# A change to a kernel

A Trainium2 kernel in raw Bass for eight cores. Each change is traced through the code before it is run; then its result is given, and at the end why.

## The inputs

From the reference program:

~~~python
kernel_name = 'mk_seq_postln_d2_jaxref_1024_30f440'
~~~

The reference program's inputs, by name, type and shape, before any split over the cores:

~~~text
L0_attn_x: float32 [8, 2048, 1024]
L0_attn_Wi: float32 [128, 1024]
L0_attn_bi: float32 [128]
L0_attn_Ws: float32 [128, 1024]
L0_attn_bs: float32 [128]
L0_attn_Wo: float32 [1024, 128]
L0_attn_bo: float32 [1024]
L0_attn_A: float32 [128, 128]
L0_attn_B: float32 [128, 128]
L0_attn_C: float32 [128, 128]
L0_ffn_gate_w: float32 [8, 1024]
L0_ffn_gate_b: float32 [8]
L0_ffn_w1: float32 [8, 1024, 4096]
L0_ffn_b1: float32 [8, 4096]
L0_ffn_w2: float32 [8, 4096, 1024]
L0_ffn_b2: float32 [8, 1024]
L1_attn_Wk: float32 [1024, 1024]
L1_attn_Wq: float32 [1024, 1024]
L1_attn_Wv: float32 [1024, 1024]
L1_attn_Wu: float32 [1024, 1024]
L1_attn_kln_w: float32 [64]
L1_attn_kln_b: float32 [64]
L1_attn_qln_w: float32 [64]
L1_attn_qln_b: float32 [64]
L1_ffn_W_r: float32 [1024, 1024]
L1_ffn_W_k: float32 [1024, 1024]
L1_ffn_W_v: float32 [1024, 1024]
L1_ffn_mu_r: float32 [1024]
L1_ffn_mu_k: float32 [1024]
~~~

## The kernel

This version passes the check below. Parts that the changes do not touch are left out, as marked.

~~~python
import contextlib
import numpy as np
import concourse.bass as bass
import concourse.mybir as mybir
from concourse.bass_utils import run_bass_kernel_spmd
F32 = mybir.dt.float32
BF16 = mybir.dt.bfloat16
U32 = mybir.dt.uint32
AF = mybir.ActivationFunctionType
ALU = mybir.AluOpType
AX = mybir.AxisListType
T = 2048
D = 1024
NE = 8
CAP = 640
HALF = CAP // 2
XTRA = T - CAP
ROWS = NE * T
MAIN = NE * CAP
NTILE = T // 128
EPS = 1e-5
LIM = 40.0
SEG = 64
NSEG = T // SEG
TOL = 2.0 ** -6
HELD = ("dma_start", "indirect_dma_start", "dma_start_transpose")
ENGS = ("tensor", "scalar", "vector", "sync", "gpsimd")
def build():
    nc = bass.Bass("TRN2", target_bir_lowering=False)
    def din(name, shape, dtype=F32):
        return nc.dram_tensor(name, list(shape), dtype, kind="ExternalInput").ap()
    def scratch(name, shape, dtype):
        return nc.dram_tensor(name, list(shape), dtype, kind="Internal").ap()
# ... lines 34 to 49 left out
    out_d = nc.dram_tensor("out", [T, D], F32, kind="ExternalOutput").ap()
# ... lines 51 to 61 left out
    def place(name, shape, dtype, off):
        per = int(np.prod(shape[1:])) * mybir.dt.size(dtype)
        assert off + per <= 212832, (name, off, per)
        return nc.alloc_sbuf_tensor_at(name, list(shape), dtype, offset=base + off)[:]
# ... lines 66 to 74 left out
    LG = place("LG", [128, NTILE, NE], F32, OM + 2048)
# ... lines 76 to 79 left out
    MX = place("MX", [128, NTILE], F32, OM + 3200)
# ... lines 81 to 95 left out
    OF = OH + 32768
# ... lines 97 to 108 left out
    AT = place("AT", [128, 128], BF16, OY + 6144)
    BT = place("BT", [128, 128], BF16, OY + 6400)
    CN = place("CN", [128, 128], BF16, OY + 6656)
# ... lines 112 to 152 left out
    ps = nc.psum_tensor("ps", [128, 8, 512], F32).__enter__()[:]
# ... lines 154 to 159 left out
    def E(eng, method, *args, w=(), s=None, n=1, **kw):
        need = []
        for tok in w:
            if tok is None:
                continue
            sn, v = tok
            if seen[eng].get(sn, 0) < v:
                seen[eng][sn] = v
                need.append(tok)
        if s is not None:
            s = side[0] + s
            cnt[s] = cnt.get(s, 0) + n
        into[eng].append((method, args, kw, need, s, n))
        return (s, cnt[s]) if s is not None else None
    def DV(method, *args, w=(), **kw):
        return E("vector", method, *args, w=w, s="v", **kw)
    def AC(method, *args, w=(), **kw):
        return E("scalar", method, *args, w=w, s="a", **kw)
    def GP(method, *args, w=(), **kw):
        return E("gpsimd", method, *args, w=w, s="g", **kw)
    def MM(*args, w=(), inc=False, s="p", **kw):
        in_array[0] = None
        return E("tensor", "matmul", *args, w=w, s=(s if inc else None), skip_group_check=True, **kw)
    in_array = [None]
    def hold(name, weights):
        if in_array[0] != name:
            E("tensor", "ldweights", weights)
            in_array[0] = name
    def held(out, weights, rhs, w, s):
        return E("tensor", "held_", out, weights, rhs, w=w, s=s)
    def DMA(eng, sem, out, in_, w=(), **kw):
        return E(eng, "dma_start", out=out, in_=in_, w=w, s=sem, n=16, **kw)
    def V(s):
        return (side[0] + s, cnt.get(side[0] + s, 0))
    @contextlib.contextmanager
    def only_if(flag_ap, tok, name):
        before = tuple((k, v) for k, v in cnt.items() if k[0] != "~")
        kept = {e: dict(seen[e]) for e in ENGS}
        for e in ENGS:
            inner = []
            E(e, "if_", flag_ap, inner, w=(tok,))
            kept[e][tok[0]] = max(kept[e].get(tok[0], 0), tok[1])
            into[e] = inner
        side[0] = "~" + name + "_"
        for e in ENGS:
            E(e, "wait_", w=before)
        yield
        done = tuple((k, v) for k, v in cnt.items() if k.startswith(side[0]))
        for e in ENGS:
            E(e, "wait_", w=done)
            into[e] = ops[e]
            seen[e] = kept[e]
        side[0] = ""
    def chain():
        last = [None]
        def X(eng, method, *args, **kw):
            dma = method in HELD
            last[0] = E(eng, method, *args, w=(last[0],), s="d" + eng[:2] if dma else own[eng], n=16 if dma else 1,
                        **kw)
        return X
# ... lines 220 to 233 left out
    for nt in range(4):
# ... lines 235 to 243 left out
    def in_tile(d, i):
        return d[i * 128:(i + 1) * 128, :]
# ... lines 246 to 264 left out
    def cast_x(nt):
        cast[nt, 0] = DV("tensor_copy", xTb[nt][:, 0:4, :], xTf[nt][:, 0:4, :], w=(t_xf[nt, 0],))
        cast[nt, 2] = GP("tensor_copy", xTb[nt][:, 6:8, :], xTf[nt][:, 6:8, :], w=(t_xf[nt, 1],))
        cast[nt, 1] = DV("tensor_copy", xTb[nt][:, 4:6, :], xTf[nt][:, 4:6, :], w=(t_xf[nt, 1],))
    def xb(nt, k):
        return cast[nt, 0 if k < 4 else 1 if k < 6 else 2]
# ... lines 271 to 276 left out
    def sp_mm(nt, k):
        def f():
            st["sp", nt] = MM(ps[:, 4, :], WsB[:, k, :], xTb[nt][:, k, :], start=(k == 0), stop=(k == 7),
                              w=(t_lw2, xb(nt, k), st.get(("spe", nt - 1))), inc=(k == 7))
        return f
    def sp_ev(nt):
        def f():
            lo = nt * 512
            t0 = DV("tensor_scalar", spf[:, lo:lo + 512], ps[:, 4, :], bs, None, ALU.add,
                    w=(st["sp", nt], t_bib, t_lc))
            st["spe", nt] = DV("tensor_copy", spb[:, lo:lo + 512], spf[:, lo:lo + 512], w=(t0,))
        return f
    def c_mm(S, nt, k, bank, name, free=None):
        def f():
            b = ps[:, bank, :]
            lo = nt * 512
            last = 10 if nt == 0 and name != "c1" else 9
            if k < 8:
                t = MM(b, BWi[:, k, :], xTb[nt][:, k, :], start=(k == 0), stop=False, w=(t_bwi, xb(nt, k), free))
            elif k == 8:
                t = MM(b, BT, bib, start=False, stop=False, w=(t_bib,))
            elif k == 9 and nt == 0:
                t = MM(b[:, NSEG:512], AT, spb[:, 0:512 - NSEG], start=False, stop=True, w=(st["spe", 0], t_lw2),
                       inc=(k == last))
            elif k == 9:
                t = MM(b, AT, spb[:, lo - NSEG:lo + 512 - NSEG], start=False, stop=True, w=(st["spe", nt],), inc=True)
            else:
                t = MM(b[:, 1:NSEG], AT, spb[:, T - NSEG:T - 1], start=False, stop=True, w=(st["spe", 3],), inc=True)
            if k == last:
                S[name, nt] = t
# ... lines 307 to 315 left out
    def load_w1(e, c, w=()):
        t_w1[e, c] = DMA("gpsimd", f"w1{c}", W1[:, c].rearrange("p k h -> p (k h)"), w1_d[e, c], w=w)
    def load_w2(e, c, w=()):
        t_w2[e, c] = DMA("gpsimd", f"w2{c}", W2[:, 2 * c:2 * c + 2].rearrange("p k o -> p (k o)"), w2_d[e, c], w=w)
    def bound():
        for j in range(4):
            op = ALU.max if j % 2 == 0 else ALU.add
            t = DV("tensor_reduce", lns[:, j:j + 1], lnr[:, j * 64:(j + 1) * 64], AX.X, op,
                   apply_absolute_value=True, w=(t_ln,))
        t = DV("scalar_tensor_tensor", lns[:, 4:5], lns[:, 0:1], 8.0, lns[:, 1:2], ALU.mult, ALU.add, w=(t,))
        t = DV("scalar_tensor_tensor", lns[:, 5:6], lns[:, 2:3], 8.0, lns[:, 3:4], ALU.mult, ALU.add, w=(t,))
        t = DV("tensor_tensor", lns[:, 6:7], lns[:, 4:5], lns[:, 5:6], ALU.mult, w=(t,))
        t = DV("tensor_scalar", lns[:, 7:8], lns[:, 6:7], 8.0 * LIM, None, ALU.is_gt, w=(t,))
        st["fl2"] = DV("tensor_copy", flag[0:1, 1:2], lns[:, 7:8], w=(t,))
    def three(dst, src, n, t, shape):
        r = [x[:, 0:n].rearrange("p (c e) -> p c e", e=NE) if shape else x[:, 0:n] for x in g24]
        t = DV("tensor_copy", dst(0), src, w=(t,))
        t = DV("tensor_tensor", r[0], src, dst(0), ALU.subtract, w=(t,))
        t = DV("tensor_copy", dst(1), r[0], w=(t,))
        t = DV("tensor_tensor", r[1], r[0], dst(1), ALU.subtract, w=(t,))
        return DV("tensor_copy", dst(2), r[1], w=(t,))
    def cast_o():
        st["cn"] = DV("tensor_copy", CN, CNf, w=(t_lw3f,))
        st["wo"] = GP("tensor_copy", WoB, WoF, w=(t_lw3f,))
        st["g3"] = three(lambda r: gw3[:, :, r, :], gwT, 64, t_lc, True)
    def woc():
        for j in range(2):
            t = MM(ps[:, 6 + j, :], CN, WoB[:, j * 512:(j + 1) * 512], start=True, stop=True,
                   w=(st["cn"], st["wo"], t_bwi), inc=(j == 1))
        st["woc"] = DV("tensor_copy", WoC, ps[:, 6:8, :], w=(t,))
    def woc_t():
        for c in range(8):
            t = MM(ps[:, 6 + c // 4, (c % 4) * 128:(c % 4 + 1) * 128], WoB[:, c * 128:(c + 1) * 128], CN, start=True,
                   stop=True, w=(st["woc"],), inc=(c == 7))
        st["wct"] = DV("tensor_copy", WoCT, ps[:, 6:8, :], w=(t,))
# ... lines 351 to 364 left out
    def at(t, f):
        sched.setdefault(t, []).append(f)
    def spread(items, t0, t1):
        for j, f in enumerate(items):
            at(t0 + (t1 - t0) * j // len(items), f)
    for nt in range(1, 4):
# ... lines 371 to 389 left out
    def post(S, nx):
        def load_x(i, tok=None):
            S["lx", i] = DMA("sync", f"lt{i % nx}", xt[i % nx], in_tile(x_d, i), w=(tok,))
        def store_x(i):
            S["x1s", i] = DMA("sync", f"sx{i % nx}", in_tile(x1_d, i), xt[i % nx], w=(S["x1", i],))
        def tile_z(i, after, act):
# ... lines 396 to 398 left out
            def mm(j, k):
                def f():
                    if j == 0 and k == 0:
                        S["st", i] = DV("tensor_tensor", stb[:, sl], tanh[:, sl], spf[:, sl], ALU.add,
                                        w=(S["h", i], st["spe", 3]))
                    if k == 0:
                        MM(ps[:, b + j, :], stb[:, sl], WoC[:, j * 512:(j + 1) * 512], start=True, stop=False,
                           w=(S["st", i], st["woc"], S.get(("zf", b)), S["h", 15] if after else None))
                    else:
                        S["zm", i] = MM(ps[:, b + j, :], ones_b[0:3, :], b3[:, j * 512:(j + 1) * 512], start=False,
                                        stop=True, w=(st["b3"], st["b30"], t_cb), inc=(j == 1))
                return f
# ... lines 411 to 424 left out
            def root(t, s):
                t = DV("tensor_scalar", ve[:, i:i + 1], mv[:, i, 1:2], s, EPS, ALU.mult, ALU.add, w=(t,))
                S["rs", i] = GP("tensor_tensor", rs[:, i:i + 1], ve[:, i:i + 1], mhalf[:, 0:1], ALU.pow, w=(t, t_mh))
            if act:
                S["root", i] = lambda: root(S["sq", i], 1.0 / D)
            return [mm(0, 0), mm(0, 1), mm(1, 0), mm(1, 1)], add
        def tile_all(i, act=False):
            mms, add = tile_z(i, True, act)
            for f in mms:
                f()
            add()
        def tile_n(i, act):
            z, o = xt[i % nx], x1b[i % 12]
            sc = S.get(("scg", i // 4 - 3))
            if ("root", i) in S:
                S["root", i]()
            if act:
                t = DV("scalar_tensor_tensor", nmr[:, i:i + 1], mv[:, i, 0:1], -1.0, rs[:, i:i + 1], ALU.mult,
                       ALU.mult, w=(S["rs", i],))
                S["x1b", i] = AC("activation", o, z, AF.Identity, bias=nmr[:, i:i + 1], scale=rs[:, i:i + 1],
                                 w=(t, sc))
                S["x1", i] = AC("activation", z, z, AF.Identity, bias=nmr[:, i:i + 1], scale=rs[:, i:i + 1],
                                w=(S["x1b", i],))
            else:
                S["x1", i] = DV("tensor_scalar", z, z, mv[:, i, 0:1], rs[:, i:i + 1], ALU.subtract, ALU.mult,
                                w=(S["rs", i],))
                S["x1b", i] = DV("tensor_copy", o, z, w=(S["x1", i], sc))
            store_x(i)
            if i + nx < NTILE:
                S["lx", i + nx] = DMA("sync", f"lt{i % nx}", z, in_tile(x_d, i + nx), w=(S["x1s", i], S["x1b", i]))
        def gate_x(nt):
            for k in range(8):
                t = MM(ps[0:8, 4 + nt % 2, :], gwT[:, k, :], xTf[nt][:, k, :], start=(k == 0), stop=(k == 7),
                       w=(S.get(("xf", nt)), S.get(("xg", nt - 2)), t_lc, st["sg"], S["h", 15]), inc=(k == 7))
            S["xgm", nt] = t
            S["xg", nt] = AC("activation", xgE[nt % 2], ps[0:8, 4 + nt % 2, :], AF.Identity, bias=boG,
                             w=(t, S.get(("xt", nt - 2))))
        def gate_y(nt):
            bank = 6 + nt % 2
            for i in range(4):
                b = ps[:, bank, i * NE:(i + 1) * NE]
                for r in range(3):
                    MM(b, stb[:, (4 * nt + i) * 128:(4 * nt + i + 1) * 128], G3[:, r, :], start=(r == 0), stop=False,
                       w=(st["G3"], S["st", 4 * nt + 3], S["h", 15], S.get(("rf", nt - 2)), S.get("ff")))
                t = MM(b, xgE[nt % 2][:, i * 128:(i + 1) * 128], I8, start=False, stop=True, w=(S["xg", nt], t_lc),
                       inc=(i == 3))
            S["lg", nt] = S["xt", nt] = t
        def route(nt):
            i0, n = 4 * nt, 4
            bank = 6 + nt % 2
            ts = slice(i0, i0 + n)
            L, o0, o1, M = LG[:, ts], ohs[0][:, ts], ohs[1][:, ts], Mall[:, ts]
            a, b, c, d = (tm[j][:, 0:n] for j in range(4))
            mx = tm[4][:, 0:n]
            v1, v2, vA, vB = (tv[j][:, 0:n] for j in range(4))
            def ex(x):
                return x.unsqueeze(2).broadcast_to([128, n, NE])
            def al(x):
                return x.unsqueeze(1).broadcast_to([128, n, NE])
# ... lines 484 to 511 left out
            t0 = DV("tensor_tensor", a, r, al(eoff), ALU.add, w=(t,))
            t = S["rf", nt] = DV("scalar_tensor_tensor", b, r, float(CAP), al(kadd), ALU.is_ge, ALU.mult)
            t = DV("tensor_tensor", c, a, b, ALU.add, w=(t,))
            for k, o in enumerate((o0, o1)):
# ... lines 516 to 519 left out
        def scatter(i):
            for k in range(2):
                S["sc", i] = E("gpsimd", "indirect_dma_start", out=xg_d,
                               out_offset=bass.IndirectOffsetOnAxis(ap=posU[:, i, k:k + 1], axis=0),
                               in_=x1b[i % 12], in_offset=None, w=(S["pos"], S["x1b", i], t_zf), s=f"sc{i // 4}", n=16)
            if i % 4 == 3:
                S["scg", i // 4] = S["sc", i]
        def ends():
            t = MM(ps[:, 7, 128:136], ones_b, Mc[:, NTILE, :], start=True, stop=True, w=(S["mc"], S["rf", 3]), inc=True)
            t = DV("reduce_max", flagf[:, 0:1], ps[:, 7, 128:136], AX.X, w=(t,))
            t = DV("tensor_scalar", flagf[:, 1:2], flagf[:, 0:1], float(CAP), None, ALU.is_gt, w=(t,))
# ... lines 531 to 534 left out
            t = DV("tensor_reduce", gs[0], ge[1], AX.X, ALU.add, w=(t,))
            t = DV("reciprocal", gs[1], gs[0], w=(t,))
            for k in range(2):
                t1 = DV("tensor_tensor", ge[2], ge[1], ohs[k], ALU.mult, w=(t,))
# ... lines 539 to 559 left out
    for c in range(4):
        at(40 + c, lambda c=c: load_w1(0, c, (t_xf[3, 1], st["cn"], st["wo"], t_lw2)))
    for i in range(ahead):
        mms, add = tile_z(i, False, False)
# ... lines 564 to 566 left out
        if i > 0:
            at(75 + 10 * i, lambda i=i: tile_n(i - 1, False))
    for n in range(128):
        sweep, s_ = divmod(n, 64)
# ... lines 571 to 574 left out
        if n > 0:
# ... lines 576 to 579 left out
            hold("AT", AT)
            w.append(held(o, AT, rhs, (("ac", n),), "sc_p"))
        if sweep:
            dst = tanh[:, s_ * NSEG:(s_ + 1) * NSEG]
        else:
            dst = t1[:, s_ % 2, :] if s_ < 63 else e1[:, 1:NSEG + 1]
        t = E("scalar", "activation", dst, o, AF.Tanh, w=w, s="ac")
        if sweep and s_ % 4 == 3:
            st["h", s_ // 4] = t
        for f in sched.pop(n, ()):
# ... lines 590 to 617 left out
    with only_if(flag[0:1, 2:3], st["fl3"], "s"):
        in_array[0] = None
        S = {}
        for nt in range(4):
# ... lines 622 to 639 left out
        for nt in range(4):
# ... lines 641 to 658 left out
    def mlp(e, row0, nst, xsrc, tx, tk, t_w1, t_w2):
# ... lines 660 to 662 left out
        for hb in range(32):
            bk = 2 * (hb % 2)
            for k in range(8):
                for h in range(nh):
                    tk["m1", e, hb] = MM(ps[:, bk + h, 0:hw], W1[:, hb // 2, k, (hb % 2) * 128:(hb % 2 + 1) * 128],
                                         xsrc[:, k, h * hw:(h + 1) * hw], start=(k == 0), stop=(k == 7),
                                         w=(tx, t_w1[e, hb // 2], tk.get(("a", bk))),
                                         inc=(k == 7 and h == nh - 1))
            tk["a", bk] = tk["h", hb] = AC(
                "activation", hT[:, hb, 0:n].rearrange("p (h c) -> p h c", h=nh), ps[:, bk:bk + nh, 0:hw], AF.Relu,
                bias=b1c[:, e * 32 + hb:e * 32 + hb + 1], w=(tk["m1", e, hb], t_vscan, t_pscan, t_gscan, t_gate) + t_x1all)
            yield ("m1", hb)
        for s in range(nst):
            bk = 4 + 2 * (s % 2)
            for kb in range(32):
                for h in range(2):
                    t = MM(ps[:, bk + h, :], hT[:, kb, s * 128:(s + 1) * 128], W2[:, kb, h * 512:(h + 1) * 512],
                           start=(kb == 0), stop=(kb == 31),
                           w=(tk["h", kb], t_w2[e, kb // 2], tk.get(("y", bk))),
                           inc=(h == 1 and (kb == 31 or (s == nst - 1 and kb % 2 == 1))))
                if s == nst - 1 and kb % 2 == 1:
                    tk["m2", e, kb // 2] = t
                    yield ("m2", kb // 2)
# ... lines 686 to 692 left out
    def load_b2(e, w=()):
        tk["b2", e] = DMA("sync", "b2", b2r, b2_d[e:e + 1, :].partition_broadcast(128), w=w)
    x1p = x1_d.rearrange("(s k) d -> k s d", k=NSEG)
    def load_xg(e, w=()):
        tk["xg", e] = E("sync", "dma_start_transpose", out=xgT[e % 2], in_=xg_d[e * CAP:(e + 1) * CAP, :],
                        w=w + t_scat + (t_vscan, t_gscan, t_gate), s=f"xg{e % 2}", n=16)
# ... lines 699 to 705 left out
    with only_if(flag[0:1, 0:1], t_fl, "x"):
        X = chain()
# ... lines 708 to 743 left out
    def center_load(j):
        m, k, h = j // 16, j // 2 % 8, j % 2
        src = (WqT_d, WkT_d)[m]
        st["wl", j] = DMA("sync", "wl", wqf, src[k * 128:(k + 1) * 128, h * 512:(h + 1) * 512],
                          w=(st.get(("wc", j - 1)), t_vscan, t_gate, t_pscan))
    def center_run(j):
        m, k, h = j // 16, j // 2 % 8, j % 2
        v = wqf.rearrange("p (h s) -> p h s", s=64)
        t = DV("tensor_reduce", wsum, v, AX.X, ALU.add, w=(st["wl", j], st.get(("wc", j - 1))))
        t = DV("tensor_scalar", wsum, wsum, 1.0 / 64, None, ALU.mult, w=(t,))
        t = DV("tensor_tensor", wqc.rearrange("p (h s) -> p h s", s=64), v,
               wsum.unsqueeze(2).broadcast_to([128, 8, 64]), ALU.subtract, w=(t, st.get(("ws", j - 1))))
        st["wc", j] = t
        st["ws", j] = DMA("sync", "ws", wc_d[m, k * 128:(k + 1) * 128, h * 512:(h + 1) * 512], wqc, w=(t,))
    for e in range(NE):
        if e + 1 < NE:
            load_xg(e + 1, w=(tk.get(("m1", e - 1, 31)),))
        for ev, j in mlp(e, e * CAP, CAP // 128, xgT[e % 2], tk["xg", e], tk, t_w1, t_w2):
            if ev == "y":
                if j > 0:
                    center_run(4 * e + j - 1)
                if j < 4:
                    center_load(4 * e + j)
                elif e + 1 < NE:
                    load_b2(e + 1, w=(tk["yv", e],))
            if ev == "m1" and j % 2 == 1 and e + 1 < NE:
                load_w1(e + 1, j // 2, w=(tk["m1", e, j],))
            if ev == "m2" and e + 1 < NE:
                load_w2(e + 1, j, w=(tk["m2", e, j],))
    WvS = place("WvS", [128, 8, D], BF16, 0)
    WqS = place("WqS", [128, 8, D], BF16, 16384)
    WkS = place("WkS", [128, 8, D], BF16, 32768)
    CH = (49152, 57344, OB, OY)
    x2T = [place(f"x2T{i}", [128, 8, 512], BF16, CH[i]) for i in range(4)]
    QT = [place(f"QT{g}", [128, T], BF16, O2 + g * 4096) for g in range(8)]
    KT = [place(f"KT{g}", [128, T], BF16, O2 + 32768 + g * 4096) for g in range(8)]
# ... lines 780 to 783 left out
    OR = OH + 49152
# ... lines 785 to 789 left out
    OL = OM + 3712
    lst = [place(f"lst{i}", [128, 2, 6], F32, OL + i * 64) for i in range(2)]
    lsm = [place(f"lsm{i}", [128, 4], F32, OL + 128 + i * 32) for i in range(2)]
    l1 = {}
    nln = [0]
    def ln_stats(z, w):
        j = nln[0] % 2
        nln[0] += 1
        b, m = lst[j], lsm[j]
        DV("bn_stats", b[:, 0, :], z[:, 0:512], w=(w, l1.get(("ln", j))))
        t = DV("bn_stats", b[:, 1, :], z[:, 512:1024])
        t = DV("bn_aggr", m[:, 0:2], b, w=(t,))
        t2 = DV("tensor_scalar", m[:, 2:3], m[:, 1:2], EPS, None, ALU.add, w=(t,))
        t3 = GP("tensor_tensor", m[:, 3:4], m[:, 2:3], mhalf[:, 0:1], ALU.pow, w=(t2,))
        return m[:, 0:1], m[:, 3:4], t3, j
    t_m1 = tk["m1", NE - 1, 31]
# ... lines 806 to 812 left out
    t_cb2 = DMA("sync", "cb2", cb2, cb_d[:, 384:640], w=(t_m2,))
    t_one = GP("memset", Vg[:, :, :, 64:128], 1.0, w=(t_m2,))
    def fetch(i):
        DMAi = i % 3
# ... lines 817 to 820 left out
        l1["y", i, 1] = ("cyb%d" % (i % 2), 16 * (i // 2 + 1))
        both = []
        for rows in (ROWS, MAIN):
            both.append([dict(out=dst, out_offset=None, in_=yb_d[0:rows, :],
                              in_offset=bass.IndirectOffsetOnAxis(ap=posN[:, i, k:k + 1], axis=0), sem=l1["y", i, k])
                         for k, dst in enumerate((yA[i % 3], yB[i % 2]))])
        E("gpsimd", "gather_", flag[0:1, 0:1], both,
          w=(t_m2, l1.get(("z", i - 3)), l1.get(("z", i - 2)), t_fl, t_pos) + t_y)
    def combine(i):
        z = x1c[i % 3]
        t = DV("scalar_tensor_tensor", z, yA[i % 3], gateN[:, i, 0:1], z, ALU.mult, ALU.add,
               w=(l1["x1", i], l1["y", i, 0], t_pos))
        t = l1["z", i] = DV("scalar_tensor_tensor", z, yB[i % 2], gateN[:, i, 1:2], z, ALU.mult, ALU.add,
                            w=(t, l1["y", i, 1]))
        mu, rs_, t, j = ln_stats(z, t)
        t = DV("tensor_scalar", z, z, mu, rs_, ALU.subtract, ALU.mult, w=(t,))
        l1["ln", j] = t
        l1["x2s", i] = DMA("sync", f"sx2{i % 3}", x2_d[i * 128:(i + 1) * 128, :], z, w=(t,))
        l1["x2b", i] = AC("activation", x2b[i % 2], z, AF.Copy, w=(t, l1.get(("tr", i - 2)), t_yv, t_m2))
    def transp(i, src, dst, key):
        pb = ps[:, 6 + i % 2, :].bitcast(BF16)
        for c in range(8):
            t = E("tensor", "transpose", pb[:, c * 128:(c + 1) * 128], src[:, c * 128:(c + 1) * 128], ident,
                  w=(l1[key, i], l1.get(("te", i - 2)), t_yv), s="p" if c == 7 else None)
        l1["tr", i] = t
        l1["te", i] = AC("activation", dst, pb.rearrange("p (c q) -> p c q", c=8), AF.Copy, w=(t,))
    def v_tile(i):
        for j in range(2):
            for k in range(8):
                t = MM(ps[:, 4 + j, :], x2T[i // 4][:, k, (i % 4) * 128:(i % 4 + 1) * 128],
                       WvS[:, k, j * 512:(j + 1) * 512], start=(k == 0), stop=(k == 7),
                       w=(l1["te", i], t_wv, l1.get(("ve", i - 1)), t_yv), inc=(j == 1 and k == 7))
        l1["ve", i] = AC("activation", Vg[:, i].rearrange("p g (j s) -> p g j s", j=3)[:, :, 0:3:2, :],
                         ps[:, 4:6, :].rearrange("p b (g j s) -> p (b g) j s", j=2, s=64), AF.Copy, w=(t,))
    nu = [0]
    pend = []
    def qk_tail(u, dst, wS, bS, tfree):
        b, m = u % 2, u % 3
        t = MM(ps[:, 3, :], blk, sq[b], start=True, stop=True, w=(l1["sq", u], t_cb2, l1.get(("qn", u - 1))),
               inc=True)
        t = l1["qn", u] = AC("activation", rsd[b], ps[:, 3, :], AF.Ln, bias=epsc, w=(t, l1.get(("qs", u - 2))))
        t = l1["qe", u] = AC("activation", rsd[b], rsd[b], AF.Exp, scale=-0.5, w=(t,))
        t = DV("scalar_tensor_tensor", dst, ps[:, m, :], wS, rsd[b], ALU.mult, ALU.mult,
               w=(t, l1["sq", u]) + tfree)
        l1["qs", u] = t
        l1["q", u] = DV("tensor_scalar", dst, dst, bS, None, ALU.add, w=(t,))
    def qk_unit(W, tw, g, nt, dst, wS, bS, tfree=()):
        u = nu[0]
        nu[0] += 1
        b, m = u % 2, u % 3
        for k in range(8):
            if k == 4 and pend:
                qk_tail(*pend.pop())
            t = MM(ps[:, m, :], W[:, k, g * 128:(g + 1) * 128], x2T[nt][:, k, :], start=(k == 0), stop=(k == 7),
                   w=(tw, l1["te", 4 * nt + 3], l1.get(("qs", u - 3)), tk["a", 0], tk["a", 2]), inc=(k == 7))
        l1["sq", u] = AC("activation", sq[b], ps[:, m, :], AF.Square, w=(t,))
        pend.append((u, dst[:, nt * 512:(nt + 1) * 512], wS, bS, tfree))
    def front(i):
        combine(i)
        if i + 2 < NTILE:
            fetch(i + 2)
    def back(i):
        transp(i, x2b[i % 2], x2T[i // 4][:, :, (i % 4) * 128:(i % 4 + 1) * 128], "x2b")
        v_tile(i)
# ... lines 885 to 890 left out
    for nt in range(4):
# ... lines 892 to 901 left out
        for nt in range(4):
# ... lines 903 to 907 left out
    PT = [place(f"PT{i}", [128, 1024], BF16, i * 2048) for i in range(4)]
    stg = [place(f"stg{i}", [128, T], F32, 8192 + i * 8192) for i in range(2)]
    recB = [place(f"recB{i}", [128, T], F32, 24576 + i * 8192) for i in range(2)]
    sumC = [place(f"sumC{i}", [128, 16], F32, OM + 2048 + i * 64) for i in range(2)]
    rC = [place(f"rC{i}", [128, 16], F32, OM + 2176 + i * 64) for i in range(2)]
    qz = [place(f"qz{i}", [128, T], BF16, (40960, 45056, OR, OR + 4096)[i]) for i in range(4)]
    aoT = [place(f"aoT{g}", [128, T], BF16, CH[g // 2] + (g % 2) * 4096) for g in range(8)]
    with only_if(flag[0:1, 1:2], st["fl2"], "z"):
        X = chain()
# ... lines 917 to 926 left out
        for h in range(16):
            g, odd = h // 2, h % 2
            p0 = 64 * odd
            hs = slice(p0, p0 + 64)
            for qt in range(NTILE):
                qs = slice(qt * 128, (qt + 1) * 128)
                for j in range(qt // 4 + 1):
                    hi = min((j + 1) * 512, (qt + 1) * 128)
# ... lines 935 to 968 left out
            r = 0 if odd else 64
            X("vector", "tensor_copy", stg[0], ps[:, 4:8, :])
            X("sync", "dma_start", out=sumC[0], in_=stg[0][r:r + 1, :])
            X("vector", "reciprocal", rC[0], sumC[0])
            X("sync", "dma_start", out=rc_d[h].rearrange("(p j) -> p j", j=16), in_=rC[0])
            X("sync", "dma_start", out=recB[0][hs, :], in_=rc_d[h:h + 1, :].partition_broadcast(64))
            X("vector", "tensor_tensor", aoT[g][hs, :], stg[0][hs, :], recB[0][hs, :], ALU.mult)
        for g in range(8):
            X("sync", "dma_start", out=ao_d[g], in_=aoT[g])
            X("vector", "memset", QT[g], 0.0)
    at1 = {}
    steps = []
    for h in range(16):
        for half in range(2):
            for kt in range(8 * (half + 1)):
                steps.append((h, half, kt))
    later = {}
    t_qz = GP("memset", qz[0][64:128, :], 0.0, w=(t_qk, t_pqk, l1["qe", nu[0] - 1]))
    t_qz = GP("memset", qz[1][0:64, :], 0.0)
    t_qz = GP("memset", qz[2][64:128, :], 0.0)
    t_qz = GP("memset", qz[3][0:64, :], 0.0)
    def pad_q(h):
        hs = slice(64 * (h % 2), 64 * (h % 2) + 64)
        at1["qz", h] = GP("tensor_copy", qz[h % 4][hs, :], QT[h // 2][hs, :],
                          w=(t_qk, t_pqk, l1["qe", nu[0] - 1], at1.get(("sl", h - 4))))
    def s_mm(i):
        h, half, kt = steps[i]
        g, p0 = h // 2, 64 * (h % 2)
        c0 = max(half * 1024, kt * 128)
        sl = i % 2
        for j in (2 * half, 2 * half + 1):
            lo = max(c0, j * 512)
            hi = (j + 1) * 512
            if lo < hi:
                t = MM(ps[:, 2 * sl + j - 2 * half, lo - j * 512:512], KT[g][:, kt * 128:(kt + 1) * 128],
                       qz[h % 4][:, lo:hi], start=True, stop=True,
                       w=(t_qk, at1["qz", h], t_qz, at1.get(("ex", i - 2)), l1["qe", nu[0] - 1]),
                       inc=(j == 2 * half + 1))
        o = c0 - half * 1024
        at1["s", i] = at1["sl", h] = t
        at1["ex", i] = AC("activation", PT[i % 4][:, o:1024],
                          ps[:, 2 * sl:2 * sl + 2, :].rearrange("p b c -> p (b c)")[:, o:1024], AF.Exp, scale=0.125,
                          w=(t, at1.get(("av", i - 4)), t_pqk))
        if kt * 128 >= half * 1024:
            at1["mk", i] = DV("tensor_tensor", PT[i % 4][:, o:o + 128], PT[i % 4][:, o:o + 128], maskB, ALU.mult,
                              w=(at1["ex", i],))
    def av_mm(i):
        h, half, kt = steps[i]
        g, odd = h // 2, h % 2
        un = 2 * h + half
        c0 = max(half * 1024, kt * 128)
        js = [j for j in (2 * half, 2 * half + 1) if c0 < (j + 1) * 512]
        for j in reversed(js):
            lo = max(c0, j * 512)
            t = MM(ps[:, 4 + 2 * (un % 2) + j - 2 * half, lo - j * 512:512], Vg[:, kt, g, 64 * odd:64 * odd + 128],
                   PT[i % 4][:, lo - half * 1024:(j + 1) * 512 - half * 1024], start=(kt == 0), stop=(kt == 4 * j + 3),
                   w=(at1["ex", i], at1.get(("mk", i)) if c0 >= j * 512 else None, at1.get(("ev", un - 2)),
                      l1["te", NTILE - 1], l1["te", NTILE - 2], t_one) + t_comb, inc=(j == js[0]))
        at1["av", i] = t
        if kt == 8 * (half + 1) - 1:
            at1["ev", un] = DV("tensor_copy", stg[h % 2][:, half * 1024:(half + 1) * 1024],
                               ps[:, 4 + 2 * (un % 2):6 + 2 * (un % 2), :].rearrange("p b c -> p (b c)"),
                               w=(t, at1.get(("ao", h - 2)), t_pqk))
            if half == 1:
                r = 0 if odd else 64
                at1["d1", h] = DMA("sync", f"d1{h % 2}", sumC[h % 2], stg[h % 2][r:r + 1, :],
                                   w=(at1["ev", un], at1.get(("rc", h - 2)), t_pqk))
                later.setdefault(i + 6, []).append(lambda: av_rec(h))
                later.setdefault(i + 14, []).append(lambda: av_norm(h))
    def av_rec(h):
        t = at1["rc", h] = DV("reciprocal", rC[h % 2], sumC[h % 2], w=(at1["d1", h], at1.get(("d2", h - 2))))
        at1["d2", h] = DMA("sync", f"d2{h % 2}", rc_d[h].rearrange("(p j) -> p j", j=16), rC[h % 2], w=(t,))
        p0 = 64 * (h % 2)
        at1["d3", h] = DMA("sync", f"d3{h % 2}", recB[h % 2][p0:p0 + 64, :], rc_d[h:h + 1, :].partition_broadcast(64),
                           w=(at1["d2", h], at1.get(("ao", h - 2))))
    def av_norm(h):
        p0 = 64 * (h % 2)
        at1["ao", h] = (DV if h == 15 else GP)("tensor_tensor", aoT[h // 2][p0:p0 + 64, :], stg[h % 2][p0:p0 + 64, :],
                          recB[h % 2][p0:p0 + 64, :], ALU.mult, w=(at1["d3", h],))
    Wu = place("Wu", [128, 8, D], BF16, O2)
    Wkf = place("Wkf", [128, 8, D], BF16, O2 + 16384)
    Wr = place("Wr", [128, 8, D], BF16, O2 + 32768)
    Wvf = place("Wvf", [128, 8, D], BF16, O2 + 49152)
    ns = len(steps)
    for h in range(3):
        pad_q(h)
    for i in range(ns + 2):
        if i < ns:
            h, half, kt = steps[i]
            if half == 0 and kt == 4 and h + 3 < 16:
                pad_q(h + 3)
            s_mm(i)
            h, half, kt = steps[i]
            if half == 1 and kt == 15 and h in (7, 15):
                for nm, dst, src in (("fu", Wu, WuT_d), ("fr", Wr, WrT_d)) if h == 7 else (
                        ("fk", Wkf, WkfT_d), ("fv", Wvf, WvfT_d)):
                    l1[nm] = DMA("gpsimd", nm, dst, src.rearrange("(c p) m -> p c m", p=128), w=(at1["s", i],))
        if i > 1:
            av_mm(i - 2)
        for f in later.pop(i, ()):
            f()
    for i in sorted(later):
        for f in later[i]:
            f()
    t_ao = (at1["ao", 13], at1["ao", 14])
    t_ao7 = (at1["ao", 14], at1["ao", 15])
    t_av = at1["av", ns - 1]
    t_ex = at1["ex", ns - 1]
    with only_if(flag[0:1, 1:2], st["fl2"], "zz"):
        X = chain()
        for g in range(8):
            X("sync", "dma_start", out=aoT[g], in_=ao_d[g])
    x3f = [place(f"x3f{i}", [128, D], F32, i * 4096) for i in range(8)]
    xk = place("xk", [128, 8, 512], BF16, 32768)
    ka = place("ka", [128, 8, 512], BF16, 40960)
    x3T = place("x3T", [128, 8, T], BF16, OH)
    xr = place("xr", [128, 8, 512], BF16, OH + 32768)
    x2t = [place(f"x2t{i}", [128, D], F32, OH + 40960 + i * 4096) for i in range(2)]
    x3b = [place(f"x3b{i}", [128, D], BF16, OH + 49152 + i * 2048) for i in range(2)]
    rf = [place(f"rf{i}", [128, D], F32, OH + 53248 + i * 4096) for i in range(2)]
    rl = place("rl", [128, 512], BF16, OM + 2048)
    f = {}
    def x2_fetch(i):
        f["x2", i] = DMA("sync", f"fx{i % 2}", x2t[i % 2], x2_d[i * 128:(i + 1) * 128, :],
                         w=(t_av, l1["x2s", 13], l1["x2s", 14], l1["x2s", 15], f.get(("z3", i - 2))))
    lst = [place(f"lstf{i}", [128, 2, 6], F32, OM + 1536 + i * 64) for i in range(4)]
    lsm = [place(f"lsmf{i}", [128, 4], F32, OM + 1792 + i * 32) for i in range(4)]
    nslot = [0]
    sfree = {0: t_ex, 1: t_ex, 2: (at1["ev", 30], at1["ev", 31])}
    def both(x):
        return x if isinstance(x[0], tuple) else (x,)
    def slot():
        s_ = nslot[0] % 3
        nslot[0] += 1
        return s_
    def ln_rows(z, t_in):
        j = nln[0] % 4
        nln[0] += 1
        b, m = lst[j], lsm[j]
        DV("bn_stats", b[:, 0, :], z[:, 0:512], w=(t_in, f.get(("ln", j)), t_ao7[0], t_ao7[1]))
        t = DV("bn_stats", b[:, 1, :], z[:, 512:1024])
        t = DV("bn_aggr", m[:, 0:2], b, w=(t,))
        t = DV("tensor_scalar", m[:, 2:3], m[:, 1:2], EPS, None, ALU.add, w=(t,))
        t = GP("tensor_tensor", m[:, 3:4], m[:, 2:3], mhalf[:, 0:1], ALU.pow, w=(t,))
        t = DV("scalar_tensor_tensor", m[:, 2:3], m[:, 0:1], -1.0, m[:, 3:4], ALU.mult, ALU.mult, w=(t,))
        return m[:, 3:4], m[:, 2:3], t, j
    wslot = {}
    def wu_mm(i, gs):
        if i not in wslot:
            wslot[i] = slot()
        s_ = wslot[i]
        b = 2 * s_
        for j in range(2):
            for g in gs:
                t = MM(ps[:, b + j, :], aoT[g][:, i * 128:(i + 1) * 128], Wu[:, g, j * 512:(j + 1) * 512],
                       start=(g == 0), stop=(g == 7), w=(t_ao7 if g == 7 else t_ao) + (l1["fu"],) + both(sfree[s_]),
                       inc=(j == 1 and g == 7))
        return t
    def wu_tile(i, t):
        s_ = wslot[i]
        b = 2 * s_
        z = x3f[i % 8]
        t = DV("tensor_tensor", z, ps[:, b:b + 2, :], x2t[i % 2], ALU.add,
               w=(t, f["x2", i], f.get(("no", i - 8)), t_ao7[0], t_ao7[1]))
        sfree[s_] = f["z3", i] = t
        if i + 2 < NTILE:
            x2_fetch(i + 2)
        sc, sh, t, j = ln_rows(z, t)
        l1["x3b", i] = AC("activation", x3b[i % 2], z, AF.Identity, bias=sh, scale=sc,
                          w=(t, f.get(("tr", i - 2)), t_av))
        f["x3", i] = f["ln", j] = AC("activation", z, z, AF.Identity, bias=sh, scale=sc, w=(l1["x3b", i],))
    def x3_transp(i):
        pb = ps[:, 6 + i % 2, :].bitcast(BF16)
        for c in range(8):
            t = E("tensor", "transpose", pb[:, c * 128:(c + 1) * 128], x3b[i % 2][:, c * 128:(c + 1) * 128], ident,
                  w=(l1["x3b", i], f.get(("te", i - 2)), at1["ev", 31], at1["ev", 30]), s="p" if c == 7 else None)
        f["tr", i] = t
        f["te", i] = AC("activation", x3T[:, :, i * 128:(i + 1) * 128],
                        pb.rearrange("p (c q) -> p c q", c=8), AF.Copy, w=(t, t_av))
    def mix(nt, which, cs=range(8)):
        dst, mu, busy, sub = ((xk, muk, f.get(("km", nt - 1)), DV), (xr, mur, f.get(("rm", nt - 1)), GP))[which]
        lo = nt * 512
        o = 1 if nt == 0 else 0
        for c in cs:
            cur, prv = x3T[:, c, lo + o:lo + 512], x3T[:, c, lo + o - 1:lo + 511]
            t = sub("tensor_tensor", dst[:, c, o:512], cur, prv, ALU.subtract, w=(f["te", 4 * nt + 3], busy, t_av))
            if nt == 0:
                DV("tensor_scalar", dst[:, c, 0:1], x3T[:, c, 0:1], mu[:, c:c + 1], None, ALU.mult,
                   w=(f["te", 4 * nt + 3], t_av))
            f["mx", which, nt, c] = DV("scalar_tensor_tensor", dst[:, c, o:512], dst[:, c, o:512], mu[:, c:c + 1], prv,
                                       ALU.mult, ALU.add, w=(t,))
    def k_part(nt):
        for o in range(8):
            if o % 2 == 0:
                s_ = slot()
                old = both(sfree[s_])
            b = 2 * s_ + o % 2
            for c in range(8):
                t = MM(ps[:, b, :], Wkf[:, c, o * 128:(o + 1) * 128], xk[:, c, :], start=(c == 0), stop=(c == 7),
                       w=(l1["fk"], f["mx", 0, nt, c]) + old, inc=(c == 7))
            f["km", nt] = t
            t_rl = AC("activation", rl, ps[:, b, :], AF.Relu, w=(t, f.get("kv"), t_av))
            f["kv"] = sfree[s_] = f["ka", nt, o] = DV("tensor_tensor", ka[:, o, :], ps[:, b, :], rl, ALU.mult,
                                                      w=(t_rl, f.get(("vm", nt - 1))))
            mix(nt, 1, (o,))
    def rv_tile(i):
        nt, q = i // 4, i % 4
        s_ = slot()
        for j in range(2):
            for c in range(8):
                t = MM(ps[:, 2 * s_ + j, :], xr[:, c, q * 128:(q + 1) * 128], Wr[:, c, j * 512:(j + 1) * 512],
                       start=(c == 0), stop=(c == 7), w=(l1["fr"], f["mx", 1, nt, 7]) + both(sfree[s_]),
                       inc=(j == 1 and c == 7))
        f["rm", nt] = t
        r = rf[i % 2]
        sfree[s_] = t_r = AC("activation", r, ps[:, 2 * s_:2 * s_ + 2, :], AF.Sigmoid, w=(t, f.get(("st", i - 2)), t_av))
        s_ = slot()
        for j in range(2):
            for c in range(8):
                t = MM(ps[:, 2 * s_ + j, :], ka[:, c, q * 128:(q + 1) * 128], Wvf[:, c, j * 512:(j + 1) * 512],
                       start=(c == 0), stop=(c == 7), w=(l1["fv"], f["ka", nt, c]) + both(sfree[s_]),
                       inc=(j == 1 and c == 7))
        f["vm", nt] = t
        sfree[s_] = t = DV("tensor_tensor", r, ps[:, 2 * s_:2 * s_ + 2, :], r, ALU.mult, w=(t, t_r))
        z = x3f[i % 8]
        t = GP("tensor_tensor", z, z, r, ALU.add, w=(t, f["x3", i]))
        sc, sh, t, j = ln_rows(z, t)
        t = f["no", i] = f["ln", j] = AC("activation", r, z, AF.Identity, bias=sh, scale=sc, w=(t,))
        f["st", i] = DMA("sync", f"so{i % 2}", out_d[i * 128:(i + 1) * 128, :], r, w=(t,))
    x2_fetch(0)
    x2_fetch(1)
    for i in range(3):
        wu_mm(i, range(7))
    for i in range(8):
        t = wu_mm(i, (7,) if i < 3 else range(8))
        wu_tile(i, t)
        if i > 0:
            x3_transp(i - 1)
        if i == 4:
            mix(0, 0)
    x3_transp(7)
    for nt in range(4):
        k_part(nt)
        for q in range(4):
            rv_tile(4 * nt + q)
            if nt + 1 < 4:
                mix(nt + 1, 0, (2 * q, 2 * q + 1))
            if nt < 2:
                i = 4 * nt + 8 + q
                wu_tile(i, wu_mm(i, range(8)))
                if q > 0:
                    x3_transp(i - 1)
        if nt < 2:
            x3_transp(4 * nt + 11)
    E("sync", "wait_", w=tuple(f["st", i] for i in (14, 15)))
    return realize(nc, ops)
def realize(nc, ops):
    names = set()
    def named(lst):
        for method, args, kw, need, s, n in lst:
            if s is not None:
                names.add(s)
            if method == "if_":
                named(args[1])
            if method == "gather_":
                names.update(c["sem"][0] for calls in args[1] for c in calls)
    for lst in ops.values():
        named(lst)
    sems = {nm: nc.alloc_semaphore(name="s_" + nm.replace("~", "if_")) for nm in sorted(names)}
    held = {}
    def run(eng, lst):
        for method, args, kw, need, s, n in lst:
            plain = method in HELD or method in ("wait_", "if_", "gather_")
            for sn, v in need if plain else need[:-1]:
                eng.wait_ge(sems[sn], v)
            if method == "wait_":
                continue
            if method == "gather_":
                if "val" not in held:
                    held["val"] = eng.value_load(args[0])
                for cond, calls in ((held["val"] > 0, args[1][0]), (held["val"] < 1, args[1][1])):
                    with eng.If(cond):
                        for c in calls:
                            call = {k: v for k, v in c.items() if k != "sem"}
# ... lines 1253 to 1266 left out
            else:
                ins = getattr(eng, method)(*args, **kw)
            if need and not plain:
                ins._wait_ge(sems[need[-1][0]], need[-1][1])
            if s is not None:
# ... lines 1272 to 1274 left out
        def _(e):
            run(e, ops["tensor"])
        @block.scalar
        def _(e):
            run(e, ops["scalar"])
        @block.vector
        def _(e):
            run(e, ops["vector"])
        @block.sync
        def _(e):
            run(e, ops["sync"])
        @block.gpsimd
        def _(e):
            run(e, ops["gpsimd"])
    return nc
def _prep(i):
    import ml_dtypes
    bf = ml_dtypes.bfloat16
    C = np.ascontiguousarray
    def A(k):
        return np.asarray(i[k], np.float32)
# ... lines 1296 to 1306 left out
    for j, k in enumerate(("qln_w", "qln_b", "kln_w", "kln_b")):
        cf[:, 2 + j] = np.tile(A("L1_attn_" + k), 2)
# ... lines 1309 to 1340 left out
def kernel(**inputs):
# ... lines 1342 to 1345 left out
    for b in range(8):
        m = dict(shared)
        m["x"] = np.ascontiguousarray(x[b].reshape(NSEG, SEG, D).transpose(1, 0, 2)).reshape(T, D)
        m["xT"] = np.ascontiguousarray(
            x[b].reshape(NSEG, 4, 16, 8, 128).transpose(1, 4, 3, 2, 0)).reshape(4, 128, 4096)
        in_maps.append(m)
    res = run_bass_kernel_spmd(nc, in_maps, core_ids=list(range(8)))
    return np.stack([np.asarray(r["out"]) for r in res.results]).astype(np.float32)
~~~

## The check

Each version is built for the chip and then run in the instruction-level simulator with its race detector on. The run must end, and the outputs must be finite and agree with the reference within bounds. A version can fail by a data race, a semaphore race, a deadlock, NaN or inf, wrong values, a read of memory that it has not written, or a refusal by the build. The simulator fills memory that was never written with NaN and refuses most reads of bytes that still belong to an earlier tile.

## Change 1, to the kernel above

~~~diff
--- before.py
+++ after.py
@@ -1029,7 +1029,9 @@
             at1["ev", un] = DV("tensor_copy", stg[h % 2][:, half * 1024:(half + 1) * 1024],
                                ps[:, 4 + 2 * (un % 2):6 + 2 * (un % 2), :].rearrange("p b c -> p (b c)"),
                                w=(t, at1.get(("ao", h - 2)), t_pqk))
-            if half == 1:
+            if h == 15:
+                later.setdefault(i + 3, []).append(lambda: half_norm(half))
+            elif half == 1:
                 r = 0 if odd else 64
                 at1["d1", h] = DMA("sync", f"d1{h % 2}", sumC[h % 2], stg[h % 2][r:r + 1, :],
                                    w=(at1["ev", un], at1.get(("rc", h - 2)), t_pqk))
@@ -1041,9 +1043,15 @@
         p0 = 64 * (h % 2)
         at1["d3", h] = DMA("sync", f"d3{h % 2}", recB[h % 2][p0:p0 + 64, :], rc_d[h:h + 1, :].partition_broadcast(64),
                            w=(at1["d2", h], at1.get(("ao", h - 2))))
+    def half_norm(half):
+        cs = slice(half * 1024, (half + 1) * 1024)
+        t = DV("reciprocal", stg[1][0:64, cs], stg[1][0:64, cs], w=(at1["ev", 30 + half],))
+        t = DMA("sync", f"dh{half}", recB[1][64:128, cs], stg[1][0:64, cs], w=(t, at1["ao", 13]))
+        at1["hn", half] = DV("tensor_tensor", aoT[7][64:128, cs], stg[1][64:128, cs], recB[1][64:128, cs], ALU.mult,
+                             w=(t,))
     def av_norm(h):
         p0 = 64 * (h % 2)
-        at1["ao", h] = (DV if h == 15 else GP)("tensor_tensor", aoT[h // 2][p0:p0 + 64, :], stg[h % 2][p0:p0 + 64, :],
+        at1["ao", h] = GP("tensor_tensor", aoT[h // 2][p0:p0 + 64, :], stg[h % 2][p0:p0 + 64, :],
                           recB[h % 2][p0:p0 + 64, :], ALU.mult, w=(at1["d3", h],))
     Wu = place("Wu", [128, 8, D], BF16, O2)
     Wkf = place("Wkf", [128, 8, D], BF16, O2 + 16384)
@@ -1071,7 +1079,8 @@
         for f in later[i]:
             f()
     t_ao = (at1["ao", 13], at1["ao", 14])
-    t_ao7 = (at1["ao", 14], at1["ao", 15])
+    t_ao7 = (at1["ao", 14], at1["hn", 0])
+    t_ao8 = (at1["ao", 14], at1["hn", 1])
     t_av = at1["av", ns - 1]
     t_ex = at1["ex", ns - 1]
     with only_if(flag[0:1, 1:2], st["fl2"], "zz"):
@@ -1108,9 +1117,10 @@
         DV("bn_stats", b[:, 0, :], z[:, 0:512], w=(t_in, f.get(("ln", j)), t_ao7[0], t_ao7[1]))
         t = DV("bn_stats", b[:, 1, :], z[:, 512:1024])
         t = DV("bn_aggr", m[:, 0:2], b, w=(t,))
-        t = DV("tensor_scalar", m[:, 2:3], m[:, 1:2], EPS, None, ALU.add, w=(t,))
+        DV("tensor_scalar", m[:, 2:3], m[:, 1:2], EPS, None, ALU.add, w=(t,))
+        t = DV("tensor_scalar", m[:, 0:1], m[:, 0:1], -1.0, None, ALU.mult)
         t = GP("tensor_tensor", m[:, 3:4], m[:, 2:3], mhalf[:, 0:1], ALU.pow, w=(t,))
-        t = DV("scalar_tensor_tensor", m[:, 2:3], m[:, 0:1], -1.0, m[:, 3:4], ALU.mult, ALU.mult, w=(t,))
+        t = GP("tensor_tensor", m[:, 2:3], m[:, 0:1], m[:, 3:4], ALU.mult, w=(t,))
         return m[:, 3:4], m[:, 2:3], t, j
     wslot = {}
     def wu_mm(i, gs):
@@ -1121,7 +1131,7 @@
         for j in range(2):
             for g in gs:
                 t = MM(ps[:, b + j, :], aoT[g][:, i * 128:(i + 1) * 128], Wu[:, g, j * 512:(j + 1) * 512],
-                       start=(g == 0), stop=(g == 7), w=(t_ao7 if g == 7 else t_ao) + (l1["fu"],) + both(sfree[s_]),
+                       start=(g == 0), stop=(g == 7), w=((t_ao7 if i < 8 else t_ao8) if g == 7 else t_ao) + (l1["fu"],) + both(sfree[s_]),
                        inc=(j == 1 and g == 7))
         return t
     def wu_tile(i, t):
@@ -1191,35 +1201,36 @@
         f["vm", nt] = t
         sfree[s_] = t = DV("tensor_tensor", r, ps[:, 2 * s_:2 * s_ + 2, :], r, ALU.mult, w=(t, t_r))
         z = x3f[i % 8]
-        t = GP("tensor_tensor", z, z, r, ALU.add, w=(t, f["x3", i]))
-        sc, sh, t, j = ln_rows(z, t)
+        f["sum", i] = GP("tensor_tensor", z, z, r, ALU.add, w=(t, f["x3", i]))
+    def finish(i):
+        r, z = rf[i % 2], x3f[i % 8]
+        sc, sh, t, j = ln_rows(z, f["sum", i])
         t = f["no", i] = f["ln", j] = AC("activation", r, z, AF.Identity, bias=sh, scale=sc, w=(t,))
         f["st", i] = DMA("sync", f"so{i % 2}", out_d[i * 128:(i + 1) * 128, :], r, w=(t,))
     x2_fetch(0)
     x2_fetch(1)
     for i in range(3):
         wu_mm(i, range(7))
+    parts = {4: (0, 1), 5: (2, 3), 6: (4, 5), 7: (6, 7)}
     for i in range(8):
         t = wu_mm(i, (7,) if i < 3 else range(8))
         wu_tile(i, t)
         if i > 0:
             x3_transp(i - 1)
-        if i == 4:
-            mix(0, 0)
+        mix(0, 0, parts.get(i, ()))
     x3_transp(7)
     for nt in range(4):
         k_part(nt)
         for q in range(4):
-            rv_tile(4 * nt + q)
+            i = 4 * nt + q
+            rv_tile(i)
+            if 2 <= i <= 9:
+                x3_transp(i + 6)
+            if 1 <= i <= 8:
+                wu_tile(i + 7, wu_mm(i + 7, range(8)))
             if nt + 1 < 4:
-                mix(nt + 1, 0, (2 * q, 2 * q + 1))
-            if nt < 2:
-                i = 4 * nt + 8 + q
-                wu_tile(i, wu_mm(i, range(8)))
-                if q > 0:
-                    x3_transp(i - 1)
-        if nt < 2:
-            x3_transp(4 * nt + 11)
+                mix(nt + 1, 0, (2 * q, 2 * q + 1) if nt == 0 else ((), (0, 1, 2), (3, 4, 5), (6, 7))[q])
+            finish(i)
     E("sync", "wait_", w=tuple(f["st", i] for i in (14, 15)))
     return realize(nc, ops)
 def realize(nc, ops):
~~~

### Trace

1. The diff, hunk by hunk.
- `av_mm`: head 15 queues `half_norm(half)` at i+3 for each half, in place of d1, `av_rec(15)` and `av_norm(15)`.
- `half_norm`: in-place reciprocal on stg[1][0:64], a DMA on new semaphores dh0/dh1 to recB[1][64:128], and a product into aoT[7][64:128]. `av_norm` is always GP.
- `t_ao7` now holds ao14 and hn0; `t_ao8` holds ao14 and hn1.
- `ln_rows`: the mean is negated on Vector, and the shift product moves to GP.
- `wu_mm`: waits t_ao7 for i < 8, otherwise t_ao8.
- `rv_tile` is split into itself and `finish`; mix(0,0) is cut into pairs at i = 4..7.
- The final loop gets new places for transposes, wu tiles and mixes.

2. Do the queued calls fire with the right values? A head has 8+16 = 24 steps, so ns = 384. Head 15 half 0 is steps 360..367. av_mm(367) runs at loop 369 and queues key 370, which `later.pop` takes. Half 1 ends at 383; av_mm(383) runs at 385, the last trip, and key 386 goes to `for i in sorted(later)`. `half` is local to each av_mm call, so the lambda keeps 0 and 1. `at1["ao", 13]`: step 335 + 14 = 349, emitted before 370. ao14: 359 + 14 = 373, before `t_ao` is formed.

3. Is the arithmetic of `half_norm` right? For odd heads the left operand is `Vg[:, kt, g, 64 * odd:64 * odd + 128]`, columns 64..191. `Vg[:, :, :, 64:128]` is 1.0, so PSUM rows 0..63 all hold the sum and rows 64..127 hold values. This agrees with the former `r = 0 if odd else 64`. The reciprocal therefore covers 64 identical rows, the DMA moves [64, 1024] F32 to partitions 64..127, and the product's three operands start at partition 64. All operands are SBUF, written under those names by ev30/ev31 and dh.

4. Are its accesses ordered? The reciprocal waits ev 30+half. The DMA waits the reciprocal and ao13, the last reader of recB[1]. The product waits the DMA's full 16. ev31 writes stg[1] columns 1024..2047 while half_norm(0) touches 0..1023. dh0 and dh1 carry one DMA each, so no increments mix. aoT[7] shares bytes with x2T[3], whose matmuls precede the av matmuls that ev30 waits for on the in-order PE.

5. Removed: the wait on the whole of head 15 for x3f writes. Is stg[1] overwritten before hn1? stg[1] is 16384..24575, which is x3f[4] and x3f[5]. `wu_tile(4)` now waits ao14, hn0, its matmul and its x2 fetch, and that matmul waits hn0. The suspicion is a race with the hn1 product or the dh1 DMA. hn1 is a Vector instruction emitted before any wu_tile, and it waited dh1. The writes to x3f[4] and x3f[5] are also Vector, and before them `bn_aggr` of tiles 0..3 waited on "v" counts later than hn1's. Since "v" is incremented by each Vector instruction of a strict FIFO engine, those counts include hn1's completion. The writes are ordered by a semaphore.

6. xk at 32768..40959 is exactly recB[1]. mix(0,0) for which=0 uses Vector for both instructions, beginning at i = 4, so the same "v" waits order it after hn1. x3f[2], [3] (stg[0]) and x3f[6], [7] (recB[0]) belong to head 14, and `t_ao7[0]` is ao14. rl covers sumC/rC; their last user is head 14 (d1, rc, d2), which ao14 follows through d3, and rl's matmul follows a Vector mix behind the ao14 wait.

7. Does every Wu read have its aoT columns? Tiles i < 8 read columns up to 1023, written by hn0. Tile 8 reads 1024..1151 and takes t_ao8 with hn1. Rows 0:64 of aoT[7] come from ao14, present in both tuples. The precedence `((t_ao7 if i < 8 else t_ao8) if g == 7 else t_ao) + (...)` is as needed.

8. `ln_rows`. The negation `m[:, 0:1]` has no wait. Its predecessor on Vector waits the bn_aggr token, so bn_aggr has completed before that one starts, and the negation follows it. pow waits the negation's token, a later "v" count that includes the EPS add. The GP product waits pow's "g" token, reads -mean and rstd, and writes m[:, 2:3], which pow has finished reading. Result -mean*rstd, as before. The consumer waits the GP token. The next user of slot j waits f["ln", j], set after each call. [128,1] SBUF operands suit GP.

9. The first loop. `mix(0, 0, parts.get(i, ()))` with () loops zero times. At i = 4 x3_transp(3) has just set te 3. Parts cover channels 0..7 before k_part(0).

10. Final loop, first trips. i=0: rv_tile(0), mix(1,0,(0,1)) needing te 7 (present), finish(0). i=1: wu_tile(8) writes x3f[0] and waits f["no", 0], set by finish(0). x3b[0] waits tr 6, present. i=2: x3_transp(8), then wu_tile(9) into x3f[1] with no 1 and x3b[1] with tr 7.

11. Middle and last. i=5 (nt=1, q=1): x3_transp(11) precedes mix(2,0,(0,1,2)), which looks up te 11. At q=0 the tuple is empty, so te 11 is not looked up early. i=8: x3_transp(14), wu_tile(15) with no 7. i=9: x3_transp(15), then mix(3,0,...) needs te 15, present. 3+3+2 channels make 8 before k_part(3). rv_tile(8) needs x3 8, emitted at i=1; rv_tile(15) needs x3 15, emitted at i=8.

12. Moved mixes overwrite xk: mix(nt+1, 0) waits f["km", nt], set by k_part(nt). The k_part(nt) mix of xr needs te 4nt+3: 11 and 15 are set by i=5 and 9.

13. rf[i%2] between rv_tile and finish: finish(i) comes before rv_tile(i+1), and rv_tile(i+2) waits st i before its sigmoid. bn_stats waits f["sum", i], so z and r are settled; the activation into r follows the GP sum that read r. Store semaphores so0/so1 therefore never hold two DMAs in flight.

14. PSUM: slots take banks 0..5 and each sfree is updated by the reader before the next `slot()` returns it, since wu_tile follows its wu_mm at once. Transposes use 6/7 with te i-2. In k_part `old` is captured at even o, unchanged.

15. Deadlock? Every token is made before it is named in a wait, in one global emission order; Sync's x2_fetch(i+9) waits z3 of i+7, which needs nothing from store i. No cycle exists. The final wait on st 14 and 15 stands, and st 13 was waited by tile 15's sigmoid.

16. Parts of `realize` and `run` are left out. Two new semaphores join a set whose total cannot be counted here.

17. Weighing: no fault is found. The riskiest new access is the x3f[5] write over stg[1] without a direct hn1 wait; the line closing it is `t = DV("bn_aggr", m[:, 0:2], b, w=(t,))` of the earlier tiles on the same engine. The forecast is that it passes.

Verdict before the run: it passes the check (chance of passing: 90 in 100).

### Result

The version passed the check.

## Why change 1 passed

A near version failed with a data race:

~~~text
RaceCondition: Single-core race (core 0)
WRITE(x3f0_242) without proper synchronization with prior op WRITE(x3f0_242) which is Pool instruction #429, but this WRITE is only synchronized with Pool instructions through #428.
Prior Instruction I-43803 :  PL TensorTensor wait:S[s_v]>=1115 out=[dt.float32@x3f0_242_set:[[1024, 128], [1, 1024]]] in=[dt.float32@x3f0_242_set:[[1024, 128], [1, 1024]], dt.float32@rf0_258_set:[[1024, 128], [1, 1024]]] op=AluOpType.add  update:S[s_g]++1
[cut]
~~~

From that version to this one:

~~~diff
--- before.py
+++ after.py
@@ -1225,13 +1225,11 @@
             i = 4 * nt + q
             rv_tile(i)
-            if nt < 2:
-                wu_tile(i + 8, wu_mm(i + 8, range(8)))
+            if 2 <= i <= 9:
+                x3_transp(i + 6)
+            if 1 <= i <= 8:
+                wu_tile(i + 7, wu_mm(i + 7, range(8)))
             if nt + 1 < 4:
-                mix(nt + 1, 0, (2 * q, 2 * q + 1))
+                mix(nt + 1, 0, (2 * q, 2 * q + 1) if nt == 0 else ((), (0, 1, 2), (3, 4, 5), (6, 7))[q])
             finish(i)
-            if nt < 2 and q > 0:
-                x3_transp(i + 7)
-        if nt < 2:
-            x3_transp(4 * nt + 11)
     E("sync", "wait_", w=tuple(f["st", i] for i in (14, 15)))
     return realize(nc, ops)
~~~

The easiest break was the reuse of the eight `x3f` slots once `rv_tile` was split. `wu_tile` writes `z = x3f[i % 8]` on Vector and orders this by `f.get(("no", i - 8))`. That token is made only in `finish`, and a missing key gives None, which `E` skips. This rule comes from the code.

The near version called `wu_tile(i + 8, ...)` before `finish(i)`. At i = 0, tile 8 looked up `("no", 0)` before it existed. Its write to `x3f[0]` then had no wait covering `f["sum", 0]`. The message names that Pool add: output `x3f0`, inputs `x3f0` and `rf0`, Pool instruction #429, with the later write ordered only through #428. The later instruction is cut off; it is likely tile 8's Vector add.

The passing version uses `if 1 <= i <= 8:` and `wu_tile(i + 7, wu_mm(i + 7, range(8)))`. At i = 1, tile 8 needs `no` 0, made by `finish(0)` one trip earlier; at i = 8, tile 15 needs `no` 7. The activation behind `no` waits through `ln_rows` for the sum, so the wait covers the Pool write and the last read. `if 2 <= i <= 9:` makes `te` 11 and 15 before the mixes that name them.

On a chip. No chip run of this version is shown, and a pass in the simulator leaves that open.

The trace in hindsight. Step 10 decided it: "waits f["no", 0], set by finish(0)" names the token whose absence the near run reports. Step 11 closes the matching lookups of `te` 11 and 15, and step 13 the `rf` reuse. Step 17 ranked the `x3f[5]` write over `stg[1]` as riskiest; the near run shows how easily the tile 8 reuse breaks, and step 10 had already closed that.

Recounted: keys 370 and 386, `ao` 13 and 14 at 349 and 373, and channels 3+3+2 = 8 all hold.

Step 16 rested on left-out lines for the semaphore total; the accepted build settles it. The pass also settles, for the checker only, the indirect ordering argued in steps 5 and 6.

To carry over. When one helper is split and its token is read through `.get`, check for the first and last trips that the part which stores the token is emitted before every lookup, since a missing key silently removes the wait.
